# A change to a kernel

A Trainium2 kernel in raw Bass. Each change is traced through the code before it is run; then its result is given, and at the end why.

## The inputs

From the reference program:

~~~python
kernel_name = 'mk_hybrid_d1_jaxref_r8_39ab5f'
~~~

The reference program's inputs, by name, type and shape:

~~~text
L0_attn_a_content: float32 [4, 1024, 128]
L0_attn_a_Wq: float32 [128, 128]
L0_attn_a_Wk: float32 [128, 128]
L0_attn_a_Wv: float32 [128, 128]
L0_attn_b_w_qkv: float32 [384, 128]
L0_attn_b_w_out: float32 [128, 128]
L0_attn_b_b_out: float32 [128]
L0_ffn_router_w: float32 [128, 8]
L0_ffn_expert_bias: float32 [8]
L0_ffn_w1: float32 [8, 128, 128]
L0_ffn_w2: float32 [8, 128, 128]
L0_ffn_w3: float32 [8, 128, 128]
L0_ffn_sw1: float32 [128, 128]
L0_ffn_sw2: float32 [128, 128]
L0_ffn_sw3: float32 [128, 128]
~~~

## The kernel

This version passes the check below. Parts that the changes do not touch are left out, as marked.

~~~python
from contextlib import ExitStack
import numpy as np
import concourse.bass as bass
from concourse import mybir
F32 = mybir.dt.float32
BF16 = mybir.dt.bfloat16
F32R = mybir.dt.float32r
ALU = mybir.AluOpType
ACT = mybir.ActivationFunctionType
AX = mybir.AxisListType
P = 128
B = 4
S = 1024
D = 128
HD = 8
NG = 4
GH = 4
GR = GH * HD
NT = S // P
TILES = B * NT
CHUNK = 512
CT = CHUNK // P
CHUNKS = B * S // CHUNK
HALVES = S // CHUNK
E = 8
NE = E + 1
PRODUCTS = 3
ROWS = PRODUCTS * HD
MAXROW = ROWS
TILE_ROWS = 32
LIMBS = 2
SLOTS = 4
HEADS = NG * GH
EPS = 1e-5
SCALE = float(HD) ** -0.5
DMA = 16
GROUPS = B * NG
UNITS = NT * HALVES * 2
BLOCKS = HALVES * NT
EXPS = BLOCKS * GH
STEPS = GROUPS * UNITS
EXP_HEADS = (2, 3, 0, 1)
FFN_UNITS = HALVES * NE
LAYER_UNITS = B * FFN_UNITS
PROB_SLOTS = 4
E_BANKS = 3
WEIGH_LAG = 2
SUMS_AT = 6
A_LEAD = 44
B_LEAD = 96
B_RATE = 0.9
RELOAD = 10
LOADS = 2 * GH
ONE, TWO = "one bank", "two banks"
RING = {"turn": ONE, "v": ONE, "logits": ONE, "h1": ONE, "y": ONE, "exp": ONE, "oturn": ONE, "omix": ONE,
        "qk": TWO, "scores": TWO, "maxima": TWO, "sums": TWO, "h3": TWO}
class Buffers:
    pass
def heads_of(unit):
    pair = unit % 2
    return 2 * pair, 2 * pair + 1
def tile_half_of(unit):
    return divmod(unit % UNITS // 2, HALVES)
def group_of(n):
    return n // GROUPS, n % GROUPS // NG, n % NG
def masked_after(n):
    return n < GROUPS
# ... lines 68 to 78 left out
def diagonal(blk):
    return masked_after(blk // BLOCKS) and blk % BLOCKS % NT // CT == blk % BLOCKS // NT
def spread(work, first, last):
    out = {}
    for i, item in enumerate(work):
        out.setdefault(first + i * (last - first) // max(len(work), 1), []).append(item)
    return out
def normed(layer, c):
    return [("stats", layer, c), ("apply", layer, c)]
def projected(layer, c):
    uses = 2 if layer == 2 else 1
    return ([("turn", layer, c)] + [("qk", layer, c, use) for use in range(uses)]
            + [("v", layer, c), ("store", layer, c)])
def prepared(layer, c):
    return normed(layer, c) + [("turn", layer, c), ("logits", layer, c)]
def scores_of(unit):
    items = [("scores", unit)]
    if unit % UNITS == 1 and unit % STEPS > 1:
        items.append(("maxima", unit // UNITS - 1))
    if unit % STEPS == STEPS - 1:
        items.append(("maxima", unit // UNITS))
    return items
def attention(layer, lead, rate, side):
    base = layer * GROUPS
    at = {}
    for unit in range(lead, STEPS):
        n = unit // UNITS
        step = int((unit - lead) / rate)
        if n >= SLOTS and rate < 1:
            step = max(step, UNITS * (n - SLOTS + 1) + RELOAD)
        at.setdefault(step, []).append(unit)
    items = []
    for step in range(STEPS):
        blk, part = divmod(step + layer * STEPS, 2)
        n = blk // BLOCKS
        if step % UNITS == 0:
            following = n + SLOTS - 1
            if n > base and following < base + GROUPS:
                items.append(("load", following))
        for unit in at.get(step, ()):
            items += scores_of(unit + layer * STEPS)
        if step % UNITS == SUMS_AT and n > base:
            items.append(("sums", n - 1))
        items += side.get(step, [])
        for k in range(2):
            items.append(("exp", blk, part * 2 + k))
            whole = blk + 1 - WEIGH_LAG - base * BLOCKS
            if part and not k and whole > 0 and whole % NT == 0:
                items.append(("copy", *divmod(whole // NT - 1 + base * HALVES, HALVES)))
        if part and diagonal(blk):
            items.append(("mask", blk))
        if blk >= WEIGH_LAG + base * BLOCKS:
            items.append(("weigh", blk - WEIGH_LAG, part))
    last = (base + GROUPS) * BLOCKS
    for blk in range(last - WEIGH_LAG, last):
        items += [("weigh", blk, 0), ("weigh", blk, 1)]
    items += [("copy", base + GROUPS - 1, HALVES - 1), ("sums", base + GROUPS - 1)]
    return items
def feed_forward(layer, side):
    first = layer // 2 * LAYER_UNITS
    items = [("h1", first), ("h3", first)]
    for k in range(LAYER_UNITS):
        items += side.get(k, [])
        if k + 1 < LAYER_UNITS:
            items += [("h1", first + k + 1), ("h3", first + k + 1)]
        items.append(("y", first + k))
        if layer == 3 and k % NE == NE - 1:
            items.append(("out", k // NE))
    return items
def add_side(side, more):
    for at, items in more.items():
        side.setdefault(at, []).extend(items)
def make_plan():
    plan = []
    for c in range(4):
        plan += normed(0, c) + projected(0, c)
        if c == 1:
            plan += [("load", n) for n in range(SLOTS)] + [("wsplit",)]
    rest = [item for c in range(4, CHUNKS) for item in normed(0, c) + projected(0, c)]
    side = spread(rest, 0, A_LEAD - 4)
    for unit in range(A_LEAD):
        plan += scores_of(unit) + side.get(unit, [])
    side = {}
    for b in range(2):
        for h in range(HALVES):
            add_side(side, spread(prepared(1, b * HALVES + h), (b + 1) * NG * UNITS + SUMS_AT + 4 + 8 * h,
                                  (b + 1) * NG * UNITS + SUMS_AT + 12 + 8 * h))
    add_side(side, {STEPS - 30: [("chain", 1, 0)], STEPS - 20: [("chain", 1, 1)], 60: [("bweights",)]})
    plan += attention(0, A_LEAD, 1.0, side)
    side = {}
    for b in range(2, B):
        at = (b - 1) * FFN_UNITS
        for h in range(HALVES):
            add_side(side, spread(prepared(1, b * HALVES + h), at + 1 + 4 * h, at + 5 + 4 * h))
        add_side(side, {at + 11: [("chain", 1, b)]})
    late = []
    for c in range(CHUNKS):
        work = normed(2, c) + projected(2, c)
        at = (c + 1) * NE + 1
        if at + 6 < LAYER_UNITS:
            add_side(side, spread(work, at, at + 6))
        else:
            late += work
        if c == 1:
            add_side(side, {at + 7: [("load", GROUPS + n) for n in range(SLOTS)]})
    begin = 2 * NE + 14
    for unit in range(B_LEAD):
        at = begin + unit * (LAYER_UNITS - begin) // B_LEAD
        add_side(side, {at: scores_of(unit + STEPS)})
    plan += feed_forward(1, side)
    side = spread(late, 2, 42)
    for b in range(B - 1):
        begin = (b + 1) * NG * UNITS + SUMS_AT + 2
        mixing = [item for h in range(HALVES) for item in (("oturn", b * HALVES + h), ("omix", b * HALVES + h))]
        add_side(side, spread(mixing, begin, begin + 16))
        if b < 2:
            for h in range(HALVES):
                add_side(side, spread(prepared(3, b * HALVES + h), begin + 20 + 8 * h, begin + 28 + 8 * h))
    add_side(side, {STEPS - 30: [("chain", 3, 0)], STEPS - 20: [("chain", 3, 1)]})
    plan += attention(1, B_LEAD, B_RATE, side)
    side = {}
    add_side(side, spread([item for h in range(HALVES) for item in (("oturn", 6 + h), ("omix", 6 + h))], 2, 8))
    for b in range(2, B):
        at = (b - 1) * FFN_UNITS
        for h in range(HALVES):
            add_side(side, spread(prepared(3, b * HALVES + h), at + 1 + 4 * h, at + 5 + 4 * h))
        add_side(side, {at + 11: [("chain", 3, b)]})
    plan += feed_forward(3, side)
    return plan
class Counts:
    def __init__(self, plan):
        self.uses = {ONE: {}, TWO: {}}
        self.kind = {}
        for item in plan:
# ... lines 213 to 217 left out
        self.turns, self.scaled = {}, {}
        for item in plan:
# ... lines 220 to 224 left out
        for item in plan:
# ... lines 226 to 228 left out
    def use(self, *item):
        return self.uses[RING[item[0]]][item]
    def nth(self, *item):
        return self.kind[item[0]][item]
    def readers_of_turn(self, t):
        item = next(item for item, k in self.turns.items() if k == t)
        if item[0] == "oturn":
            return [("omix", item[1])]
        _, layer, c = item
        if layer % 2:
            return [("logits", layer, c)]
        return [("qk", layer, c, 1 if layer == 2 else 0), ("v", layer, c)]
def allocate(nc, ctx):
    m = Buffers()
    def sb(name, shape, dt=F32):
        return ctx.enter_context(nc.sbuf_tensor(name, shape, dt))
# ... lines 245 to 257 left out
    m.stats = sb("stats", [P, 2, CT, 6])
    m.mv = sb("mv", [P, 2, CT, 2])
    m.shifted = sb("shifted", [P, 2, CT])
    m.mean = sb("mean", [P, TILES])
    m.rstd = sb("rstd", [P, TILES])
    m.expo = sb("expo", [P, CT])
    m.xn = sb("xn", [P, 2, CHUNK])
    m.xt = sb("xt", [P, 2, CHUNK])
    m.x_hi, m.x_lo = (sb(name, [P, 2, S], F32R) for name in ("x_hi", "x_lo"))
    m.limbs = sb("limbs", [P, LIMBS, 2 * CHUNK], F32R)
    m.prod_c = sb("prod_c", [P, 2 * CHUNK])
    m.prod_s = sb("prod_s", [P, 2 * CHUNK])
# ... lines 270 to 288 left out
    m.logits = sb("logits", [P, 2, NT, E])
# ... lines 290 to 292 left out
    ps_one = ctx.enter_context(nc.psum_tensor("ps_one", [P, 2, CHUNK], F32))
    ps_two = ctx.enter_context(nc.psum_tensor("ps_two", [P, 2, 2 * CHUNK], F32))
    ps_sum = ctx.enter_context(nc.psum_tensor("ps_sum", [P, 2, CHUNK], F32))
# ... lines 296 to 298 left out
    m.qk_rows = nc.dram_tensor("qk_rows", (B, 2, PRODUCTS, P, S), F32R, kind="Internal").ap()
    return m
def signals(nc, ctx):
    s = Buffers()
    def sem(name):
        return ctx.enter_context(nc.semaphore(name))
    s.x_loaded = [sem(f"x_loaded{b}") for b in range(B)]
    s.a_weights, s.raw_weights, s.b_weights, s.other_weights = (
        sem(f"{k}_weights") for k in ("a", "raw", "b", "other"))
    s.cleared, s.constants, s.w_high, s.w_split = (sem(k) for k in ("cleared", "constants", "w_high", "w_split"))
    s.moments, s.stats_done, s.stats_kept, s.shifted, s.rstd_done, s.xn_done = (
        sem(k) for k in ("moments", "stats_done", "stats_kept", "shifted", "rstd_done", "xn_done"))
    s.filled = {ONE: sem("filled_one"), TWO: sem("filled_two")}
    s.freed = {ONE: sem("freed_one"), TWO: sem("freed_two")}
    s.x_low, s.product, s.rotated, s.high, s.low = (sem(k) for k in ("x_low", "product", "rotated", "high", "low"))
    s.stored = sem("stored")
    s.group_loaded = [sem(f"group_loaded{slot}") for slot in range(SLOTS)]
    s.combined, s.split, s.max_loaded = (sem(k) for k in ("combined", "split", "max_loaded"))
    s.masked, s.weighed, s.acc_copied, s.acc_cleared = (
        sem(k) for k in ("masked", "weighed", "acc_copied", "acc_cleared"))
    s.inverted, s.headed = (sem(k) for k in ("inverted", "headed"))
    s.silu_done, s.added = sem("silu_done"), sem("added")
    s.biased = sem("biased")
    s.step, s.exped, s.gated = (sem(k) for k in ("step", "exped", "gated"))
    s.put = sem("put")
    return s
def tile_cols(tile):
    return slice(tile * D, (tile + 1) * D)
def chunk_cols(c):
    return slice(c * CHUNK, (c + 1) * CHUNK)
def half_slot(c):
    return c // HALVES % 2, slice(c % HALVES * CHUNK, (c % HALVES + 1) * CHUNK)
def ffn_unit(k):
    c, e = divmod(k % LAYER_UNITS, NE)
    return 1 + k // LAYER_UNITS * 2, c, e
def sync_program(sp, m, s, a, out, plan, counts):
    def first_loads():
        def x_load(b):
            sp.dma_start(m.x[:, b * NT * D:(b + 1) * NT * D].rearrange("p (t d) -> p t d", d=D),
                         a["x"][b, :, :].rearrange("(t p) d -> p t d", p=P)).then_inc(s.x_loaded[b], DMA)
        x_load(0)
        for dst, src in ((m.w_q[:, 0, 0, :], a["a_wq"]), (m.w_q[:, 1, 0, :], a["a_wk"]), (m.w_v[:, :], a["a_wv"])):
            sp.dma_start(dst, src).then_inc(s.a_weights, DMA)
        for b in range(1, B):
            x_load(b)
        for n, (routed, shared) in enumerate((("w1", "sw1"), ("w3", "sw3"))):
            sp.dma_start(m.raw_w13[:, n, 0:E, :], a[routed].rearrange("e i o -> i e o")).then_inc(s.raw_weights, DMA)
            sp.dma_start(m.raw_w13[:, n, E, :], a[shared]).then_inc(s.raw_weights, DMA)
        sp.dma_start(m.w2[:, 0:E, :], a["w2"].rearrange("e i o -> i e o")).then_inc(s.other_weights, DMA)
        sp.dma_start(m.w2[:, E, :], a["sw2"]).then_inc(s.other_weights, DMA)
        for dst, src in ((m.w_out[:, :], a["b_wout"]), (m.b_out[:, :], a["b_bias"].partition_broadcast(P)),
                         (m.w_router[:, :], a["router"]), (m.e_bias[:, :], a["e_bias"].partition_broadcast(P))):
            sp.dma_start(dst, src).then_inc(s.other_weights, DMA)
    def b_weights():
        last = ("qk", 0, CHUNKS - 1, 0), ("v", 0, CHUNKS - 1)
        for item in last:
            sp.wait_ge(s.filled[RING[item[0]]], counts.use(*item) + 1)
        for dst, src in ((m.w_q[:, 0, 0, :], a["b_wq"]), (m.w_q[:, 1, 0, :], a["b_wk"]),
                         (m.w_q[:, 0, 1, :], a["b_wq_swapped"]), (m.w_q[:, 1, 1, :], a["b_wk_swapped"]),
                         (m.w_v[:, :], a["b_wv"]), (m.rope[:, :, :], a["rope"])):
            sp.dma_start(dst, src).then_inc(s.b_weights, DMA)
    def store(layer, c):
        b, h = divmod(c, HALVES)
        n = counts.nth("store", layer, c)
        for limb, done in ((0, s.high), (1, s.low)):
            sp.wait_ge(done, n + 1)
            for i, order in enumerate(((0, 0, 1), (0, 1, 0))):
                for row in range(PRODUCTS):
                    if order[row] == limb:
                        sp.dma_start(m.qk_rows[b, i, row, :, h * CHUNK:(h + 1) * CHUNK].bitcast(F32),
                                     m.limbs[:, limb, i * CHUNK:(i + 1) * CHUNK].bitcast(F32)).then_inc(s.stored, DMA)
    def load(n):
        layer, b, g = group_of(n)
        sp.wait_ge(s.stored, DMA * 2 * PRODUCTS * (counts.nth("store", layer * 2, b * HALVES + 1) + 1))
        if n >= SLOTS:
            last = ("exp", (n - SLOTS + 1) * BLOCKS - 1, GH - 1)
            sp.wait_ge(s.filled[ONE], counts.use(*last) + 1)
        for i, dst in enumerate((m.qx, m.kx)):
            for h in range(GH):
                sp.dma_start(dst[TILE_ROWS * h:TILE_ROWS * h + ROWS, n % SLOTS, :].bitcast(F32),
                             m.qk_rows[b, i, :, g * GR + h:(g + 1) * GR:GH, :].bitcast(F32)
                             ).then_inc(s.group_loaded[n % SLOTS], DMA)
    def load_maxima(n):
        for limb in range(LIMBS):
            sp.wait_ge(s.split, LIMBS * n + limb + 1)
            for h in range(GH):
                row = TILE_ROWS * h + MAXROW + limb
                sp.dma_start(m.qx[row:row + 1, n % SLOTS, :].bitcast(F32).rearrange("p (t q) -> p t q", q=P),
                             m.mlimbs[h * NT:(h + 1) * NT, limb, :].bitcast(F32)).then_inc(s.max_loaded, DMA)
    def store_out(c):
        b, h = divmod(c, HALVES)
        sp.wait_ge(s.added, counts.scaled[("y", LAYER_UNITS + (c + 1) * NE - 1)] + 1)
        rows = out[b, h * CHUNK:(h + 1) * CHUNK, :].rearrange("(t p) d -> p t d", p=P)
        sp.dma_start(rows, m.x[:, chunk_cols(c)].rearrange("p (t d) -> p t d", d=D)).then_inc(s.put, DMA)
    first_loads()
    for kind, *of in plan:
# ... lines 395 to 402 left out
        elif kind == "out":
            store_out(*of)
    sp.wait_ge(s.put, DMA * CHUNKS)
    sp.wait_ge(s.a_weights, DMA * 3)
    sp.wait_ge(s.b_weights, DMA * 6)
    sp.wait_ge(s.raw_weights, DMA * 4)
    sp.wait_ge(s.other_weights, DMA * 6)
def pool_program(pool, m, s, plan, counts):
    def clear():
# ... lines 412 to 426 left out
    def split_weights():
        pool.wait_ge(s.raw_weights, DMA * 4)
        for n in range(2):
            pool.tensor_scalar(m.w_hi[:, n, :, :], m.raw_w13[:, n, :, :], 1.0, 0.0, ALU.mult, ALU.add
                               ).then_inc(s.w_high, 1)
            pool.wait_ge(s.w_high, n + 1)
            pool.tensor_tensor(m.w_lo[:, n, :, :], m.raw_w13[:, n, :, :], m.w_hi[:, n, :, :].bitcast(F32),
                               ALU.subtract).then_inc(s.w_split, 1)
    def deviations(layer, c):
        i = counts.nth("stats", layer, c)
        pool.wait_ge(s.stats_kept, i + 1)
        if i >= 2:
            pool.wait_ge(s.rstd_done, i - 1)
        pool.tensor_scalar(m.shifted[:, i % 2, :], m.mv[:, i % 2, :, 1], EPS, 0.0, ALU.add, ALU.add
                           ).then_inc(s.shifted, 1)
        pool.wait_ge(s.shifted, i + 1)
        pool.tensor_tensor(m.rstd[:, c * CT:(c + 1) * CT], m.shifted[:, i % 2, :], m.expo[:, :], ALU.pow
                           ).then_inc(s.rstd_done, 1)
    def apply(layer, c):
        i = counts.nth("apply", layer, c)
        pool.wait_ge(s.rstd_done, counts.nth("stats", layer, c) + 1)
        if i >= 2:
            turned = [item for item in counts.turns if item[0] == "turn"][i - 2]
            pool.wait_ge(s.filled[ONE], counts.use(*turned) + 1)
        for t in range(CT):
            tile = c * CT + t
            last = pool.tensor_scalar(m.xn[:, i % 2, t * P:(t + 1) * P], m.x[:, tile_cols(tile)],
                                      m.mean[:, tile:tile + 1], m.rstd[:, tile:tile + 1], ALU.subtract, ALU.mult)
        last.then_inc(s.xn_done, 1)
    def low_of_x(layer, c):
        slot, cols = half_slot(c)
        t = counts.turns[("turn", layer, c)]
        pool.wait_ge(s.freed[ONE], counts.use("turn", layer, c) + 1)
        pool.tensor_tensor(m.x_lo[:, slot, cols], m.xt[:, t % 2, :], m.x_hi[:, slot, cols].bitcast(F32),
                           ALU.subtract).then_inc(s.x_low, 1)
    def rotate(layer, c):
        pool.wait_ge(s.product, c + 1)
        pool.tensor_tensor(m.prod_c[:, :], m.prod_c[:, :], m.prod_s[:, :], ALU.add).then_inc(s.rotated, 1)
        n = counts.nth("store", layer, c)
        pool.wait_ge(s.high, n + 1)
        pool.tensor_tensor(m.limbs[:, 1, :], m.prod_c[:, :], m.limbs[:, 0, :].bitcast(F32), ALU.subtract
                           ).then_inc(s.low, 1)
    def split_max(n):
        pool.wait_ge(s.freed[TWO], counts.use("maxima", n) + 1)
        if n:
            pool.wait_ge(s.max_loaded, DMA * LIMBS * GH * n)
        pool.tensor_scalar(m.mlimbs[:, 0, :], m.turned_max[:, :], 1.0, 0.0, ALU.mult, ALU.add).then_inc(s.split, 1)
        pool.wait_ge(s.split, LIMBS * n + 1)
        pool.tensor_tensor(m.mlimbs[:, 1, :], m.turned_max[:, :], m.mlimbs[:, 0, :].bitcast(F32), ALU.subtract
                           ).then_inc(s.split, 1)
    def mask(blk):
        d = counts.nth("mask", blk)
        pool.wait_ge(s.freed[ONE], counts.use("exp", blk, GH - 1) + 1)
        if d >= 2:
            earlier = [item for item in counts.kind["mask"]][d - 2][1]
            pool.wait_ge(s.weighed, earlier + 1)
        at = blk % CT * P
        pool.tensor_tensor(m.pdiag[:, d % 2, :, :], m.probs[:, blk % PROB_SLOTS, :, at:at + P],
                           m.causal[:, :].unsqueeze(1).to_broadcast([P, GH, P]), ALU.mult).then_inc(s.masked, 1)
    def add_heads(n):
        _, b, g = group_of(n)
        cols = m.x[:, b * NT * D:(b + 1) * NT * D].rearrange("p (t d) -> p t d", t=NT)[:, :, g * GR:(g + 1) * GR]
        pool.wait_ge(s.freed[TWO], counts.use("sums", n) + 1)
        pool.tensor_tensor(cols, cols, m.heads[:, :, :, :].rearrange("p t h d -> p t (h d)"), ALU.add
                           ).then_inc(s.headed, 1)
    def add_scaled(item, c):
        i = counts.scaled[item]
        x = m.x[:, chunk_cols(c)]
        pool.wait_ge(s.freed[ONE], counts.use(*item) + 1)
        if i:
            pool.wait_ge(s.added, i)
        pool.tensor_tensor(x, x, m.scaled[:, i % 2, :], ALU.add).then_inc(s.added, 1)
    def add_bias(c):
        x = m.x[:, chunk_cols(c)].rearrange("p (t d) -> p t d", d=D)
        pool.wait_ge(s.added, counts.scaled[("y", (c + 1) * NE - 1)] + 1)
        pool.wait_ge(s.other_weights, DMA * 6)
        pool.wait_ge(s.xn_done, counts.nth("apply", 2, c) + 1)
        pool.wait_ge(s.stats_kept, counts.nth("stats", 2, c) + 1)
        pool.tensor_tensor(x, x, m.b_out[:, :].unsqueeze(1).to_broadcast([P, CT, D]), ALU.add).then_inc(s.biased, 1)
    clear()
    for item in plan:
        kind, *of = item
        if kind == "wsplit":
            split_weights()
        elif kind == "stats":
            deviations(*of)
        elif kind == "apply":
            apply(*of)
            if of[0] == 2:
                add_bias(of[1])
        elif kind == "turn" and of[0] % 2:
            low_of_x(*of)
        elif kind == "qk" and of[2] == 1:
            rotate(*of[:2])
        elif kind == "maxima":
            split_max(*of)
        elif kind == "mask":
            mask(*of)
        elif kind == "sums" and masked_after(of[0]):
            add_heads(*of)
# ... lines 527 to 531 left out
def scalar_program(act, m, s, plan, counts):
    def take(item):
        count = counts.use(*item)
        act.wait_ge(s.filled[ONE], count + 1)
        return m.one[count % E_BANKS]
    def turn(item):
        bank = take(item)
        t = counts.turns[item]
        if t >= 2:
            for reader in counts.readers_of_turn(t - 2):
                act.wait_ge(s.filled[RING[reader[0]]], counts.use(*reader) + 1)
            done = [k for k in counts.turns if k[0] == "turn" and k[1] % 2 and counts.turns[k] <= t - 2]
            if done:
                act.wait_ge(s.x_low, len(done))
        if item[0] == "oturn" or item[1] % 2 == 0:
            act.activation(m.xt[:, t % 2, :], bank, ACT.Copy).then_inc(s.freed[ONE], 1)
            return
        layer, c = item[1:]
        act.activation(m.xt[:, t % 2, :], bank, ACT.Copy)
        slot, cols = half_slot(c)
        before = layer // 2 * LAYER_UNITS + (c // HALVES - 1) * FFN_UNITS - 1
        if before >= 0:
            act.wait_ge(s.filled[TWO], counts.use("h3", before) + 1)
        act.activation(m.x_hi[:, slot, cols], bank, ACT.Copy).then_inc(s.freed[ONE], 1)
    def high_limb(layer, c, use):
        n = counts.nth("store", layer, c)
        if n:
            act.wait_ge(s.stored, DMA * 2 * PRODUCTS * n)
        if layer == 0:
            count = counts.use("qk", layer, c, use)
            act.wait_ge(s.filled[TWO], count + 1)
            source = m.two[count % 2]
        else:
            act.wait_ge(s.rotated, c + 1)
            source = m.prod_c[:, :]
        act.activation(m.limbs[:, 0, :], source, ACT.Copy).then_inc(s.high, 1)
    def values(layer, c):
        bank = take(("v", layer, c)).rearrange("p (t n d h) -> p t n h d", t=CT, n=NG, h=GH)
        act.wait_ge(s.constants, 1)
        if layer == 2:
            act.wait_ge(s.weighed, GROUPS * BLOCKS)
        for n in range(NG):
            last = act.activation(m.vg[:, c * CT:(c + 1) * CT, n * GH:(n + 1) * GH, 0:HD], bank[:, :, n, :, :], ACT.Copy)
        last.then_inc(s.freed[ONE], 1)
# ... lines 576 to 584 left out
    def copy_sums(n, half):
        act.wait_ge(s.weighed, BLOCKS * n + NT * (half + 1))
        if n:
            act.wait_ge(s.filled[TWO], counts.use("sums", n - 1) + 1)
        act.activation(m.sums[:, half * CHUNK:(half + 1) * CHUNK], m.acc, ACT.Copy).then_inc(s.acc_copied, 1)
    def keep_logits(layer, c):
        bank = take(("logits", layer, c))
        b, h = divmod(c, HALVES)
        chains = [item for item in counts.kind["chain"] if item[2] % 2 == b % 2 and
                  counts.nth(*item) < counts.nth("chain", layer, b)]
        if chains:
            act.wait_ge(s.gated, counts.nth(*chains[-1]) + 1)
        act.activation(m.logits[:, b % 2, h * CT:(h + 1) * CT, :].rearrange("p t e -> p (t e)"), bank[:, 0:CT * E],
                       ACT.Copy).then_inc(s.freed[ONE], 1)
    def chain_exp(layer, b):
        i = counts.nth("chain", layer, b)
        act.wait_ge(s.step, CHAIN * i + 2)
        act.activation(m.room[:, 0, :, :], m.room[:, 0, :, :], ACT.Exp).then_inc(s.exped, 1)
    def gate_silu(k):
        bank = take(("h1", k))
        if k >= 2:
            act.wait_ge(s.freed[TWO], counts.use("h3", k - 2) + 1)
        act.activation(m.silu[:, k % 2, :], bank, ACT.Silu).then_inc(s.silu_done, 1)
        act.wait_ge(s.silu_done, k + 1)
        act.sem_inc(s.freed[ONE], 1)
    def scale(item):
        bank = take(item)
        layer, c, e = ffn_unit(item[1])
        i = counts.scaled[item]
        act.wait_ge(s.gated, counts.nth("chain", layer, c // HALVES) + 1)
        act.wait_ge(s.constants, 1)
        if i >= 2:
# ... lines 617 to 621 left out
    def mixed(item):
        bank = take(item)
        i = counts.scaled[item]
        if i >= 2:
            act.wait_ge(s.added, i - 1)
        act.activation(m.scaled[:, i % 2, :], bank, ACT.Copy).then_inc(s.freed[ONE], 1)
    for item in plan:
        kind, *of = item
        if kind in ("turn", "oturn"):
            turn(item)
        elif kind == "qk" and of[2] == (1 if of[0] == 2 else 0):
            high_limb(*of)
        elif kind == "v":
            values(*of)
        elif kind == "exp":
            exponent(*of)
        elif kind == "copy":
            copy_sums(*of)
# ... lines 640 to 649 left out
CHAIN = 19
def vector_program(dve, m, s, plan, counts):
    def take(item):
        count = counts.use(*item)
        dve.wait_ge(s.filled[TWO], count + 1)
        return m.two[count % 2]
    def statistics(layer, c):
        i = counts.nth("stats", layer, c)
        b = c // HALVES
        if layer == 0:
            dve.wait_ge(s.x_loaded[b], DMA)
        elif layer == 1:
            dve.wait_ge(s.headed, (b + 1) * NG)
        elif layer == 2:
            dve.wait_ge(s.added, counts.scaled[("y", (c + 1) * NE - 1)] + 1)
        else:
            dve.wait_ge(s.added, counts.scaled[("omix", c)] + 1)
        if i >= 2:
            dve.wait_ge(s.rstd_done, i - 1)
        for t in range(CT):
            dve.bn_stats(m.stats[:, i % 2, t, :], m.x[:, tile_cols(c * CT + t)]).then_inc(s.moments, 1)
        dve.wait_ge(s.moments, (i + 1) * CT)
        for t in range(CT):
            dve.bn_aggr(m.mv[:, i % 2, t, :], m.stats[:, i % 2, t, :]).then_inc(s.stats_done, 1)
        dve.wait_ge(s.stats_done, (i + 1) * CT)
        applied = [item for item in counts.kind["apply"] if item[2] == c and item[1] < layer]
        if applied:
            dve.wait_ge(s.xn_done, counts.nth(*applied[-1]) + 1)
        dve.tensor_copy(m.mean[:, c * CT:(c + 1) * CT], m.mv[:, i % 2, :, 0]).then_inc(s.stats_kept, 1)
    def low_limb(layer, c):
        ps = take(("qk", layer, c, 0))
        dve.wait_ge(s.high, counts.nth("store", layer, c) + 1)
        dve.tensor_tensor(m.limbs[:, 1, :], ps, m.limbs[:, 0, :].bitcast(F32), ALU.subtract).then_inc(s.low, 1)
        dve.wait_ge(s.low, counts.nth("store", layer, c) + 1)
        dve.sem_inc(s.freed[TWO], 1)
    def rope_product(layer, c, use):
        ps = take(("qk", layer, c, use))
        dve.wait_ge(s.b_weights, DMA * 6)
        n = counts.nth("store", layer, c)
        if c and use == 0:
            dve.wait_ge(s.low, n)
        if c and use:
            dve.wait_ge(s.rotated, c)
        h = c % HALVES
        table = m.rope[:, use, h * CHUNK:(h + 1) * CHUNK].unsqueeze(1).to_broadcast([P, 2, CHUNK])
        dst = m.prod_s if use else m.prod_c
        dve.tensor_tensor(dst[:, :].rearrange("p (i n) -> p i n", i=2), ps.rearrange("p (i n) -> p i n", i=2), table,
                          ALU.mult).then_inc(s.freed[TWO], 1)
        if use:
            dve.wait_ge(s.freed[TWO], counts.use("qk", layer, c, use) + 1)
            dve.sem_inc(s.product, 1)
    def take_max(unit):
        ps = take(("scores", unit))
        i, half = tile_half_of(unit)
        first = heads_of(unit)[0] * NT + i
        dve.tensor_reduce(m.negmax[:, unit // UNITS % 2, half, first:first + NT + 1:NT],
                          ps.rearrange("p (h k) -> p h k", h=2), AX.X, ALU.max, negate=True
                          ).then_inc(s.freed[TWO], 1)
    def combine(n):
        last = counts.use("scores", (n + 1) * UNITS - 1)
        dve.wait_ge(s.freed[TWO], last + 1)
        if n:
            dve.wait_ge(s.split, LIMBS * n)
        dve.tensor_tensor(m.lowest[:, :], m.negmax[:, n % 2, 0, :], m.negmax[:, n % 2, 1, :], ALU.min
                          ).then_inc(s.combined, 1)
    def copy_max(n):
        ps = take(("maxima", n))
        dve.tensor_copy(m.turned_max[:, :], ps[0:GH * NT, 0:P]).then_inc(s.freed[TWO], 1)
    def finish(n):
        ps = take(("sums", n))
        _, b, g = group_of(n)
        src = ps.rearrange("p (t h r) -> p t h r", t=NT, h=GH)
        dve.reciprocal(m.recip[:, :, :, :], src[:, :, :, HD:HD + 1]).then_inc(s.inverted, 1)
        dve.wait_ge(s.inverted, n + 1)
        if masked_after(n):
            if n:
                dve.wait_ge(s.headed, n)
            dst = m.heads[:, :, :, :]
        else:
            if b >= 2:
                dve.wait_ge(s.filled[ONE], counts.use("oturn", (b - 2) * HALVES + 1) + 1)
            dst = m.attn[:, b % 2, :].rearrange("p (t n h d) -> p t n h d", t=NT, n=NG, h=GH)[:, :, g, :, :]
        dve.tensor_tensor(dst, src[:, :, :, 0:HD], m.recip[:, :, :, :].to_broadcast([P, NT, GH, HD]), ALU.mult
                          ).then_inc(s.freed[TWO], 1)
    def gated_hidden(k):
        ps = take(("h3", k))
        dve.wait_ge(s.silu_done, k + 1)
        if k >= 2:
            dve.wait_ge(s.filled[ONE], counts.use("y", k - 2) + 1)
        dve.tensor_tensor(m.hid[:, k % 2, :], m.silu[:, k % 2, :], ps[:, 0:CHUNK], ALU.mult).then_inc(s.freed[TWO], 1)
    def chain(layer, b):
        i = counts.nth("chain", layer, b)
        logits = m.logits[:, b % 2, :, :]
        prob, sel, eq, hot, sel2, hot2 = (m.room[:, n, :, :] for n in range(6))
        small, rank = m.small, m.rank[:, :, :]
        done = [CHAIN * i]
        def wide(k):
            return small[:, k, :].unsqueeze(2).to_broadcast([P, NT, E])
        def then(ins):
            done[0] += 1
            ins.then_inc(s.step, 1)
            dve.wait_ge(s.step, done[0])
        last = ("logits", layer, b * HALVES + 1)
        dve.wait_ge(s.freed[ONE], counts.use(*last) + 1)
# ... lines 754 to 773 left out
        dve.sem_inc(s.gated, 1)
    dve.memset(m.acc, 0.0).then_inc(s.acc_cleared, 1)
    for item in plan:
        kind, *of = item
        if kind == "stats":
            statistics(*of)
        elif kind == "qk":
            if of[0] == 0:
                low_limb(*of[:2])
            else:
                rope_product(*of)
        elif kind == "scores":
            take_max(*of)
        elif kind == "maxima":
            combine(*of)
            copy_max(*of)
        elif kind == "sums":
            finish(*of)
        elif kind == "h3":
            gated_hidden(*of)
        elif kind == "chain":
            chain(*of)
def tensor_program(pe, m, s, plan, counts):
    def bank_of(item):
        count = counts.use(*item)
        if count >= E_BANKS:
            pe.wait_ge(s.freed[ONE], count - E_BANKS + 1)
        return m.one[count % E_BANKS]
    def slot_of(item):
        count = counts.use(*item)
        if count >= 2:
            pe.wait_ge(s.freed[TWO], count - 1)
        return m.two[count % 2]
    def turn(layer, c):
        i = counts.nth("apply", layer, c)
        pe.wait_ge(s.xn_done, i + 1)
        bank = bank_of(("turn", layer, c))
        for t in range(CT):
            last = pe.transpose(bank[:, t * P:(t + 1) * P], m.xn[:, i % 2, t * P:(t + 1) * P], m.ident[:, :])
        last.then_inc(s.filled[ONE], 1)
    def turn_heads(c):
        b, h = divmod(c, HALVES)
        pe.wait_ge(s.freed[TWO], counts.use("sums", GROUPS + (b + 1) * NG - 1) + 1)
        bank = bank_of(("oturn", c))
        for t in range(CT):
            tile = h * CT + t
            last = pe.transpose(bank[:, t * P:(t + 1) * P], m.attn[:, b % 2, tile * D:(tile + 1) * D], m.ident[:, :])
        last.then_inc(s.filled[ONE], 1)
    def queries_keys(layer, c, use):
        t = counts.turns[("turn", layer, c)]
        pe.wait_ge(s.freed[ONE], counts.use("turn", layer, c) + 1)
        pe.wait_ge(s.b_weights if layer else s.a_weights, DMA * (6 if layer else 3))
        slot = slot_of(("qk", layer, c, use))
        for i in range(2):
            last = pe.matmul(slot[:, i * CHUNK:(i + 1) * CHUNK], m.w_q[:, i, use, :], m.xt[:, t % 2, :],
                             start=True, stop=True)
        last.then_inc(s.filled[TWO], 1)
    def values(layer, c):
        t = counts.turns[("turn", layer, c)]
        bank = bank_of(("v", layer, c))
        for k in range(CT):
            last = pe.matmul(bank[:, k * D:(k + 1) * D], m.xt[:, t % 2, k * P:(k + 1) * P], m.w_v[:, :],
                             start=True, stop=True, skip_group_check=True)
        last.then_inc(s.filled[ONE], 1)
# ... lines 838 to 850 left out
    def turn_max(n):
        pe.wait_ge(s.combined, n + 1)
        slot = slot_of(("maxima", n))
        pe.transpose(slot[0:GH * NT, 0:P], m.lowest[:, :], m.ident[:, :]).then_inc(s.filled[TWO], 1)
    def turn_sums(n):
        pe.wait_ge(s.acc_copied, HALVES * (n + 1))
        slot = slot_of(("sums", n))
        for t in range(NT):
            last = pe.transpose(slot[:, t * P:(t + 1) * P], m.sums[:, t * P:(t + 1) * P], m.ident[:, :])
        last.then_inc(s.filled[TWO], 1)
# ... lines 861 to 863 left out
        rows = slice(TILE_ROWS * h, TILE_ROWS * h + MAXROW + LIMBS)
# ... lines 865 to 879 left out
        for k, (kind, q0, q1) in enumerate(pieces_of(n, j, half, part)):
# ... lines 881 to 900 left out
    def hidden(k, w, dst):
        layer, c, e = ffn_unit(k)
        slot, cols = half_slot(c)
        x_hi, x_lo = m.x_hi[:, slot, cols], m.x_lo[:, slot, cols]
        for i, (weights, x) in enumerate(((m.w_hi, x_hi), (m.w_hi, x_lo), (m.w_lo, x_hi))):
            last = pe.matmul(dst, weights[:, w, e, :], x, start=i == 0, stop=i == 2)
        return last
    def first_hidden(k):
        layer, c, e = ffn_unit(k)
        pe.wait_ge(s.x_low, counts.nth("logits", layer, c) + 1)
        pe.wait_ge(s.w_split, 2)
        hidden(k, 0, bank_of(("h1", k))).then_inc(s.filled[ONE], 1)
    def second_hidden(k):
        hidden(k, 1, slot_of(("h3", k))[:, 0:CHUNK]).then_inc(s.filled[TWO], 1)
# ... lines 915 to 923 left out
    def mix_heads(c):
        t = counts.turns[("oturn", c)]
        pe.wait_ge(s.freed[ONE], counts.use("oturn", c) + 1)
        bank = bank_of(("omix", c))
        for k in range(CT):
            last = pe.matmul(bank[:, k * D:(k + 1) * D], m.xt[:, t % 2, k * P:(k + 1) * P], m.w_out[:, :],
                             start=True, stop=True, skip_group_check=True)
        last.then_inc(s.filled[ONE], 1)
# ... lines 932 to 962 left out
    plan = make_plan()
    counts = Counts(plan)
# ... lines 965 to 969 left out
        def _(sp):
            sync_program(sp, m, s, a, out, plan, counts)
        @block.gpsimd
        def _(pool):
            pool_program(pool, m, s, plan, counts)
        @block.scalar
        def _(act):
            scalar_program(act, m, s, plan, counts)
        @block.vector
        def _(dve):
            vector_program(dve, m, s, plan, counts)
        @block.tensor
        def _(pe):
            tensor_program(pe, m, s, plan, counts)
# ... lines 984 to 998 left out
def _rope_tables():
    half = HD // 2
    inv = (1.0 / 10000.0 ** (np.arange(0, HD, 2, dtype=np.float32) / np.float32(HD))).astype(np.float32)
    angle = (np.arange(S, dtype=np.float32)[:, None] * inv[None, :]).astype(np.float32).astype(np.float64)
    cos, sin = np.cos(angle).T, np.sin(angle).T
    rows = np.stack([np.concatenate([cos, cos]), np.concatenate([-sin, sin])])
    rows = np.broadcast_to(rows[:, None, :, None, :], (2, NG, 2 * half, GH, S)).reshape(2, P, S)
    return np.ascontiguousarray(rows.transpose(1, 0, 2)).astype(np.float32)
def kernel(**inputs):
# ... lines 1008 to 1012 left out
    args = {k[3:]: nc.dram_tensor(k, v.shape, F32, kind="ExternalInput").ap() for k, v in arrays.items()}
    out = nc.dram_tensor("out_dram", (B, S, D), F32, kind="ExternalOutput").ap()
# ... lines 1015 to 1018 left out
~~~

## The check

Each version is built for the chip and then run in the instruction-level simulator with its race detector on. The run must end, and the outputs must be finite and agree with the reference within bounds. A version can fail by a data race, a semaphore race, a deadlock, NaN or inf, wrong values, a read of memory that it has not written, or a refusal by the build. The simulator fills memory that was never written with NaN and refuses most reads of bytes that still belong to an earlier tile. The race detector takes semaphore waits and drains, with what follows from them, as order. Queue order serves between TensorE's matmuls and transposes, except in the row-tile case below; on another engine it does not order a compute instruction's write after an earlier compute instruction's read, whatever the distance. It also counts as data races, when nothing orders them, two engines on one PSUM bank and 32-partition quadrant, reads included; two matmuls from different row tiles of one tiling mode into one bank and quadrant; and two Pool instructions in which different Q7 cores both read or both write the same 16 partitions, the cores being counted from each operand's start partition. A wait on an engine's compute instruction covers its earlier compute instructions. Most reads of SBUF or PSUM bytes last written under another tensor's name are refused, padding included.

## Change 1, to the kernel above

~~~diff
--- before.py
+++ after.py
@@ -51,6 +51,7 @@
 B_RATE = 0.9
 RELOAD = 10
 LOADS = 2 * GH
+STORES = 3
 ONE, TWO = "one bank", "two banks"
 RING = {"turn": ONE, "v": ONE, "logits": ONE, "h1": ONE, "y": ONE, "exp": ONE, "oturn": ONE, "omix": ONE,
         "qk": TWO, "scores": TWO, "maxima": TWO, "sums": TWO, "h3": TWO}
@@ -83,20 +84,29 @@
     for i, item in enumerate(work):
         out.setdefault(first + i * (last - first) // max(len(work), 1), []).append(item)
     return out
-def normed(layer, c):
-    return [("stats", layer, c), ("apply", layer, c)]
-def projected(layer, c):
-    uses = 2 if layer == 2 else 1
-    return ([("turn", layer, c)] + [("qk", layer, c, use) for use in range(uses)]
-            + [("v", layer, c), ("store", layer, c)])
-def prepared(layer, c):
-    return normed(layer, c) + [("turn", layer, c), ("logits", layer, c)]
+def staged(at, *stages):
+    out = {}
+    for later, item in stages:
+        out.setdefault(at + later, []).append(item)
+    return out
+def projected_a(c):
+    return [("stats", 0, c), ("apply", 0, c), ("turn", 0, c), ("qk", 0, c, 0), ("high", 0, c), ("low", 0, c),
+            ("v", 0, c), ("store", 0, c)]
+def projected_b(c, at, pace):
+    stages = (("stats", 2, c), ("apply", 2, c), None, ("turn", 2, c), ("qk", 2, c, 0), ("qk", 2, c, 1),
+              ("rotate", 2, c), ("v", 2, c), ("high", 2, c), ("low", 2, c), ("store", 2, c))
+    return staged(at, *((int(k * pace), item) for k, item in enumerate(stages) if item))
+def prepared(layer, c, at, pace):
+    stages = (("stats", layer, c), ("apply", layer, c), None, None, ("turn", layer, c), None, ("logits", layer, c))
+    return staged(at, *((int(k * pace), item) for k, item in enumerate(stages) if item))
+def mixed_heads(c, at):
+    return staged(at, (0, ("oturn", c)), (3, ("omix", c)))
 def scores_of(unit):
     items = [("scores", unit)]
     if unit % UNITS == 1 and unit % STEPS > 1:
         items.append(("maxima", unit // UNITS - 1))
-    if unit % STEPS == STEPS - 1:
-        items.append(("maxima", unit // UNITS))
+    if unit % UNITS == UNITS - 1:
+        items.append(("combine", unit // UNITS))
     return items
 def attention(layer, lead, rate, side):
     base = layer * GROUPS
@@ -107,6 +117,7 @@
         if n >= SLOTS and rate < 1:
             step = max(step, UNITS * (n - SLOTS + 1) + RELOAD)
         at.setdefault(step, []).append(unit)
+    add_side(side, {max(at) + 1: [("maxima", base + GROUPS - 1)]})
     items = []
     for step in range(STEPS):
         blk, part = divmod(step + layer * STEPS, 2)
@@ -150,59 +161,61 @@
         side.setdefault(at, []).extend(items)
 def make_plan():
     plan = []
-    for c in range(4):
-        plan += normed(0, c) + projected(0, c)
-        if c == 1:
-            plan += [("load", n) for n in range(SLOTS)] + [("wsplit",)]
-    rest = [item for c in range(4, CHUNKS) for item in normed(0, c) + projected(0, c)]
-    side = spread(rest, 0, A_LEAD - 4)
+    for c in range(2):
+        plan += projected_a(c)
+    plan += [("load", 0)]
+    rest = [("load", 1)]
+    for c in range(2, CHUNKS):
+        rest += projected_a(c)
+        rest += {2: [("load", 2)], 3: [("load", 3), ("wsplit",)]}.get(c, [])
+    side = spread(rest, 1, A_LEAD - 4)
     for unit in range(A_LEAD):
         plan += scores_of(unit) + side.get(unit, [])
-    side = {}
+    side = {60: [("bweights",)]}
     for b in range(2):
         for h in range(HALVES):
-            add_side(side, spread(prepared(1, b * HALVES + h), (b + 1) * NG * UNITS + SUMS_AT + 4 + 8 * h,
-                                  (b + 1) * NG * UNITS + SUMS_AT + 12 + 8 * h))
-    add_side(side, {STEPS - 30: [("chain", 1, 0)], STEPS - 20: [("chain", 1, 1)], 60: [("bweights",)]})
+            add_side(side, prepared(1, b * HALVES + h, (b + 1) * NG * UNITS + SUMS_AT + 5 + 4 * h, 2))
+    add_side(side, {STEPS - 30: [("chain", 1, 0)], STEPS - 20: [("chain", 1, 1)]})
     plan += attention(0, A_LEAD, 1.0, side)
     side = {}
     for b in range(2, B):
-        at = (b - 1) * FFN_UNITS
+        at = (b - 2) * FFN_UNITS
         for h in range(HALVES):
-            add_side(side, spread(prepared(1, b * HALVES + h), at + 1 + 4 * h, at + 5 + 4 * h))
-        add_side(side, {at + 11: [("chain", 1, b)]})
+            add_side(side, prepared(1, b * HALVES + h, at + 1 + 4 * h, 0.7))
+        add_side(side, {at + 12: [("chain", 1, b)]})
     late = []
     for c in range(CHUNKS):
-        work = normed(2, c) + projected(2, c)
         at = (c + 1) * NE + 1
-        if at + 6 < LAYER_UNITS:
-            add_side(side, spread(work, at, at + 6))
+        if at + 9 < LAYER_UNITS:
+            add_side(side, projected_b(c, at, 0.8))
         else:
-            late += work
+            late.append(c)
         if c == 1:
-            add_side(side, {at + 7: [("load", GROUPS + n) for n in range(SLOTS)]})
+            add_side(side, {at + 9: [("load", GROUPS + n) for n in range(SLOTS)]})
     begin = 2 * NE + 14
     for unit in range(B_LEAD):
         at = begin + unit * (LAYER_UNITS - begin) // B_LEAD
         add_side(side, {at: scores_of(unit + STEPS)})
     plan += feed_forward(1, side)
-    side = spread(late, 2, 42)
+    side = {}
+    for i, c in enumerate(late):
+        add_side(side, projected_b(c, 4 + 20 * i, 2))
     for b in range(B - 1):
-        begin = (b + 1) * NG * UNITS + SUMS_AT + 2
-        mixing = [item for h in range(HALVES) for item in (("oturn", b * HALVES + h), ("omix", b * HALVES + h))]
-        add_side(side, spread(mixing, begin, begin + 16))
-        if b < 2:
-            for h in range(HALVES):
-                add_side(side, spread(prepared(3, b * HALVES + h), begin + 20 + 8 * h, begin + 28 + 8 * h))
+        begin = (b + 1) * NG * UNITS + SUMS_AT + 4
+        for h in range(HALVES):
+            add_side(side, mixed_heads(b * HALVES + h, begin + 2 * h))
+            if b < 2:
+                add_side(side, prepared(3, b * HALVES + h, begin + 10 + 4 * h, 2))
     add_side(side, {STEPS - 30: [("chain", 3, 0)], STEPS - 20: [("chain", 3, 1)]})
     plan += attention(1, B_LEAD, B_RATE, side)
     side = {}
-    add_side(side, spread([item for h in range(HALVES) for item in (("oturn", 6 + h), ("omix", 6 + h))], 2, 8))
+    for h in range(HALVES):
+        add_side(side, mixed_heads(6 + h, 2 + h))
     for b in range(2, B):
-        at = (b - 1) * FFN_UNITS
+        at = (b - 2) * FFN_UNITS + (8 if b == 3 else 0)
         for h in range(HALVES):
-            add_side(side, spread(prepared(3, b * HALVES + h), at + 1 + 4 * h, at + 5 + 4 * h))
-        add_side(side, {at + 11: [("chain", 3, b)]})
+            add_side(side, prepared(3, b * HALVES + h, at + 1 + 4 * h, 0.7))
+        add_side(side, {at + 12: [("chain", 3, b)]})
     plan += feed_forward(3, side)
     return plan
 class Counts:
@@ -326,8 +339,14 @@
     return slice(tile * D, (tile + 1) * D)
 def chunk_cols(c):
     return slice(c * CHUNK, (c + 1) * CHUNK)
+def limb_slot(m, layer, c):
+    if layer == 0 and c % 2:
+        return tuple(buf[:, :].bitcast(F32R) for buf in (m.prod_c, m.prod_s))
+    return m.limbs[:, 0, :], m.limbs[:, 1, :]
 def half_slot(c):
     return c // HALVES % 2, slice(c % HALVES * CHUNK, (c % HALVES + 1) * CHUNK)
+def early(layer, c):
+    return layer == 0 and c < 4
 def ffn_unit(k):
     c, e = divmod(k % LAYER_UNITS, NE)
     return 1 + k // LAYER_UNITS * 2, c, e
@@ -336,7 +355,10 @@
         def x_load(b):
             sp.dma_start(m.x[:, b * NT * D:(b + 1) * NT * D].rearrange("p (t d) -> p t d", d=D),
                          a["x"][b, :, :].rearrange("(t p) d -> p t d", p=P)).then_inc(s.x_loaded[b], DMA)
-        x_load(0)
+        for h in range(HALVES):
+            sp.dma_start(m.x[:, chunk_cols(h)].rearrange("p (t d) -> p t d", d=D),
+                         a["x"][0, h * CHUNK:(h + 1) * CHUNK, :].rearrange("(t p) d -> p t d", p=P)
+                         ).then_inc(s.x_loaded[0], DMA)
         for dst, src in ((m.w_q[:, 0, 0, :], a["a_wq"]), (m.w_q[:, 1, 0, :], a["a_wk"]), (m.w_v[:, :], a["a_wv"])):
             sp.dma_start(dst, src).then_inc(s.a_weights, DMA)
         for b in range(1, B):
@@ -360,16 +382,16 @@
     def store(layer, c):
         b, h = divmod(c, HALVES)
         n = counts.nth("store", layer, c)
-        for limb, done in ((0, s.high), (1, s.low)):
-            sp.wait_ge(done, n + 1)
-            for i, order in enumerate(((0, 0, 1), (0, 1, 0))):
-                for row in range(PRODUCTS):
-                    if order[row] == limb:
-                        sp.dma_start(m.qk_rows[b, i, row, :, h * CHUNK:(h + 1) * CHUNK].bitcast(F32),
-                                     m.limbs[:, limb, i * CHUNK:(i + 1) * CHUNK].bitcast(F32)).then_inc(s.stored, DMA)
+        rows = m.qk_rows[b].rearrange("c r p s -> (c r) p s")[:, :, h * CHUNK:(h + 1) * CHUNK].bitcast(F32)
+        high, low = (limb.bitcast(F32).rearrange("p (c s) -> p c s", c=2) for limb in limb_slot(m, layer, c))
+        sp.wait_ge(s.high, n + 1)
+        for r in (slice(0, 4, 3), slice(1, 6, 4)):
+            sp.dma_start(rows[r].rearrange("k p s -> p k s"), high).then_inc(s.stored, DMA)
+        sp.wait_ge(s.low, n + 1)
+        sp.dma_start(rows[2:5:2].rearrange("k p s -> p k s"), low).then_inc(s.stored, DMA)
     def load(n):
         layer, b, g = group_of(n)
-        sp.wait_ge(s.stored, DMA * 2 * PRODUCTS * (counts.nth("store", layer * 2, b * HALVES + 1) + 1))
+        sp.wait_ge(s.stored, DMA * STORES * (counts.nth("store", layer * 2, b * HALVES + 1) + 1))
         if n >= SLOTS:
             last = ("exp", (n - SLOTS + 1) * BLOCKS - 1, GH - 1)
             sp.wait_ge(s.filled[ONE], counts.use(*last) + 1)
@@ -462,6 +484,7 @@
     def rotate(layer, c):
         pool.wait_ge(s.product, c + 1)
         pool.tensor_tensor(m.prod_c[:, :], m.prod_c[:, :], m.prod_s[:, :], ALU.add).then_inc(s.rotated, 1)
+    def low_limb(layer, c):
         n = counts.nth("store", layer, c)
         pool.wait_ge(s.high, n + 1)
         pool.tensor_tensor(m.limbs[:, 1, :], m.prod_c[:, :], m.limbs[:, 0, :].bitcast(F32), ALU.subtract
@@ -510,14 +533,16 @@
             split_weights()
         elif kind == "stats":
             deviations(*of)
-        elif kind == "apply":
+        elif kind == "apply" and not early(*of):
             apply(*of)
             if of[0] == 2:
                 add_bias(of[1])
         elif kind == "turn" and of[0] % 2:
             low_of_x(*of)
-        elif kind == "qk" and of[2] == 1:
-            rotate(*of[:2])
+        elif kind == "rotate":
+            rotate(*of)
+        elif kind == "low" and of[0] == 2:
+            low_limb(*of)
         elif kind == "maxima":
             split_max(*of)
         elif kind == "mask":
@@ -553,18 +578,19 @@
         if before >= 0:
             act.wait_ge(s.filled[TWO], counts.use("h3", before) + 1)
         act.activation(m.x_hi[:, slot, cols], bank, ACT.Copy).then_inc(s.freed[ONE], 1)
-    def high_limb(layer, c, use):
+    def high_limb(layer, c):
         n = counts.nth("store", layer, c)
-        if n:
-            act.wait_ge(s.stored, DMA * 2 * PRODUCTS * n)
+        held = n - 2 if layer == 0 else n - 1
+        if held >= 0:
+            act.wait_ge(s.stored, DMA * STORES * (held + 1))
         if layer == 0:
-            count = counts.use("qk", layer, c, use)
+            count = counts.use("qk", layer, c, 0)
             act.wait_ge(s.filled[TWO], count + 1)
             source = m.two[count % 2]
         else:
             act.wait_ge(s.rotated, c + 1)
             source = m.prod_c[:, :]
-        act.activation(m.limbs[:, 0, :], source, ACT.Copy).then_inc(s.high, 1)
+        act.activation(limb_slot(m, layer, c)[0], source, ACT.Copy).then_inc(s.high, 1)
     def values(layer, c):
         bank = take(("v", layer, c)).rearrange("p (t n d h) -> p t n h d", t=CT, n=NG, h=GH)
         act.wait_ge(s.constants, 1)
@@ -629,7 +655,7 @@
         kind, *of = item
         if kind in ("turn", "oturn"):
             turn(item)
-        elif kind == "qk" and of[2] == (1 if of[0] == 2 else 0):
+        elif kind == "high":
             high_limb(*of)
         elif kind == "v":
             values(*of)
@@ -657,7 +683,7 @@
         i = counts.nth("stats", layer, c)
         b = c // HALVES
         if layer == 0:
-            dve.wait_ge(s.x_loaded[b], DMA)
+            dve.wait_ge(s.x_loaded[b], DMA * (1 + c % HALVES) if b == 0 else DMA)
         elif layer == 1:
             dve.wait_ge(s.headed, (b + 1) * NG)
         elif layer == 2:
@@ -679,15 +705,18 @@
     def low_limb(layer, c):
         ps = take(("qk", layer, c, 0))
         dve.wait_ge(s.high, counts.nth("store", layer, c) + 1)
-        dve.tensor_tensor(m.limbs[:, 1, :], ps, m.limbs[:, 0, :].bitcast(F32), ALU.subtract).then_inc(s.low, 1)
+        high, low = limb_slot(m, layer, c)
+        dve.tensor_tensor(low, ps, high.bitcast(F32), ALU.subtract).then_inc(s.low, 1)
         dve.wait_ge(s.low, counts.nth("store", layer, c) + 1)
         dve.sem_inc(s.freed[TWO], 1)
     def rope_product(layer, c, use):
         ps = take(("qk", layer, c, use))
         dve.wait_ge(s.b_weights, DMA * 6)
         n = counts.nth("store", layer, c)
-        if c and use == 0:
+        if use == 0:
             dve.wait_ge(s.low, n)
+            if c == 0:
+                dve.wait_ge(s.stored, DMA * STORES * n)
         if c and use:
             dve.wait_ge(s.rotated, c)
         h = c % HALVES
@@ -712,6 +741,17 @@
             dve.wait_ge(s.split, LIMBS * n)
         dve.tensor_tensor(m.lowest[:, :], m.negmax[:, n % 2, 0, :], m.negmax[:, n % 2, 1, :], ALU.min
                           ).then_inc(s.combined, 1)
+    def apply(layer, c):
+        i = counts.nth("apply", layer, c)
+        dve.wait_ge(s.rstd_done, counts.nth("stats", layer, c) + 1)
+        if i >= 2:
+            turned = [item for item in counts.turns if item[0] == "turn"][i - 2]
+            dve.wait_ge(s.filled[ONE], counts.use(*turned) + 1)
+        for t in range(CT):
+            tile = c * CT + t
+            last = dve.tensor_scalar(m.xn[:, i % 2, t * P:(t + 1) * P], m.x[:, tile_cols(tile)],
+                                     m.mean[:, tile:tile + 1], m.rstd[:, tile:tile + 1], ALU.subtract, ALU.mult)
+        last.then_inc(s.xn_done, 1)
     def copy_max(n):
         ps = take(("maxima", n))
         dve.tensor_copy(m.turned_max[:, :], ps[0:GH * NT, 0:P]).then_inc(s.freed[TWO], 1)
@@ -777,15 +817,17 @@
         kind, *of = item
         if kind == "stats":
             statistics(*of)
-        elif kind == "qk":
-            if of[0] == 0:
-                low_limb(*of[:2])
-            else:
-                rope_product(*of)
+        elif kind == "apply" and early(*of):
+            apply(*of)
+        elif kind == "low" and of[0] == 0:
+            low_limb(*of)
+        elif kind == "qk" and of[0] == 2:
+            rope_product(*of)
         elif kind == "scores":
             take_max(*of)
+        elif kind == "combine":
+            combine(*of)
         elif kind == "maxima":
-            combine(*of)
             copy_max(*of)
         elif kind == "sums":
             finish(*of)
~~~

### Trace

1. The hunks, in diff order.
- `STORES = 3` sets the number of DMAs per store.
- The plan helpers become staged. `high`, `low`, `rotate` and `combine` become separate plan items, and one `maxima` moves to `max(at) + 1`.
- `make_plan` puts chunks 2..7 of layer 0 between score units, and side work is re-timed.
- `limb_slot` sends odd layer-0 chunks to `prod_c`/`prod_s`. `early` marks chunks 0..3 of layer 0.
- `x_load(0)` becomes two DMAs, both on `x_loaded[0]`.
- `store` issues three DMAs on `stored`, and `load` waits on the new total.
- Pool: `apply` is skipped for early chunks, and `rotate` and `low_limb` are split.
- ACT: `high_limb` waits `stored` with `held = n - 2` in layer 0.
- DVE: `x_loaded` thresholds of 16 and 32 for b = 0, a changed `low_limb`, `rope_product` waits, a new `apply`, and `combine` apart from `copy_max`.

2. Store shapes. `m.qk_rows[b]` becomes six rows. `slice(0, 4, 3)` is rows 0 and 3, `slice(1, 6, 4)` is rows 1 and 5, and `2:5:2` is rows 2 and 4. The old orders (0,0,1) and (0,1,0) put high in rows 0, 1, 3, 5 and low in 2, 4. The rows agree. Each DMA has P first on both sides after the rearrange, and the middle size is 2. The SBUF partition stays in dim 0. Three DMAs match `STORES`.

3. First x loads. Two transfers are issued back to back, with no wait between them, each with `.then_inc(s.x_loaded[0], DMA)`. DVE `statistics(0, 0)` waits for 16 × (1 + 0) = 16, and chunk 1 waits for 32. Can 16 be reached without the h = 0 transfer? Both are in flight together. The Trainium skill's DMA page says completion is not FIFO per issuing engine, and that two in-flight DMAs on one semaphore can satisfy a wait meant for the first, because the second's early engine completions fill the count. Nothing else orders the first transfer before `dve.bn_stats(..., m.x[:, tile_cols(0)])`. The old code had one DMA per semaphore `x_loaded[b]`, so 16 was the full total. The new wait for 16 can be met by either transfer's increments. This is open and real. The wait for 32 at chunk 1 is the full total and is sound.

4. `stored` in layer 0. Old: high n waited for 6n DMAs, and store n could be issued only after high n, so the count awaited was everything issued. New: high 2 has held = 0 and waits for 16 × 3 = 48. By then ACT has done high 1, so SP may have issued the two high DMAs of store 1 alongside the low DMA of store 0. Two high DMAs of store 0 plus one of store 1 also make 48. The low DMA of store 0 might still be reading `m.limbs[:, 1, :]`, which DVE `low_limb(0, 2)` rewrites. SP's wait for 96 in `load(0)` comes after store 1 and gates only SP; ACT high 2 is not behind it. For later chunks, from high 4's wait for 144 on, this is a second ambiguous wait of the same kind.

5. Bank release order. `rest` holds 1 + 6·8 + 1 + 2 = 52 items, and item i lands at 1 + i·39//52. For chunk 2: qk is i = 4, unit 4; high is i = 5, unit 4; low is i = 6, unit 5. `scores_of(5)` precedes unit 5's side work. TWO counts are: qk of chunks 0 and 1 = 0, 1; scores 0..4 = 2..6; qk of chunk 2 = 7; scores 5 = 8; scores 6 = 9. DVE now frees in the order scores 5, then low.

6. Does PE see that inversion? After scores 4, `freed[TWO]` is 7. The reduce of scores 5 makes it 8. PE `slot_of` for scores 6 needs count − 1 = 8 and writes `m.two[1]`, the slot of qk 7. DVE `low_limb(0, 2)` reads `ps` from that same slot only after scores 5, and its release would be 9. So PE can overwrite qk's result during or before the subtraction, and ACT's high read has no order against PE either. The body that issues scores is left out, but the plan count and `slot_of` leave no other release value. This is a data race on PSUM, following from the printed plan.

7. Layer 2 qk. `rope_product` still frees at the `qk` item itself, so its order is plan order. For c = 0 it waits `s.low` ≥ 8 and `stored` ≥ 16·24, everything issued in layer 0. This covers `prod_c`/`prod_s` as limb buffers. Later, `use == 0` waits for low n, and Pool's low follows high, so both reads of `prod_c` are over. This closes.

8. `apply` on DVE for early chunks. It waits `rstd_done`, which follows Pool's pow. `m.mean` was written by DVE's own `tensor_copy` with `stats_kept`. Pool waits `stats_kept` before its pow, so the `rstd_done` wait carries that order back. The `xn` slot wait on `filled[ONE]` of turn i − 2 is kept. `xn_done` moves from DVE to Pool at apply 4. Is Pool's increment 5 ordered behind DVE's 4? Pool apply 4 waits `filled[ONE]` only for turn 2, so apply 3's increment is covered through `rstd_done` of stats 4 only: DVE issues apply 3 before the stats of chunk 4, and `stats_kept` covers its earlier instructions. This closes.

9. `combine` waits `freed[TWO]` ≥ last + 1. At unit 31, side items whose qk is still unreleased lower the total, but a DVE wait on its own later increment would then hang. For chunk 6, i = 36 + 2 = 38 is its qk if load 2, load 3 and `wsplit` are counted: chunk 2 is i = 1..8, load 2 is 9, chunk 3 is 10..17, loads and `wsplit` are 18..20, chunk 4 is 21..28, chunk 5 is 29..36, chunk 6 is 37..44. Its qk is i = 40 → unit 31, behind `combine`. Chunk 5's low is i = 34 → 26. No release is outstanding, so this closes.

10. Weighing. The wait of step 3 comes first, at the first statistics, and can be met by either of two unordered DMA increments on every schedule. Step 4 repeats the kind. Step 6 is a certain but later PSUM race, which would be named first only if the detector accepted partial DMA counts. The old code's separate semaphore per x load, group slot and full-total waits fit a strict reading. A semaphore race at `x_loaded[0]` is the forecast, with a data race the next likeliest.

Verdict before the run: it fails with a semaphore race (chance of passing: 3 in 100).

### Result

The version failed with a semaphore race.

~~~text
SemaphoreRace: DVE (I-9409) waits for semaphore $100 x_loaded0 >= 16, which can be met by SP (I-52) (incremented it to 16) and also by SP (I-53) (incremented it to 32): on hardware the wait may pass after either.
~~~

## Trying a fix

Step 3 found it: SP I-52 and I-53 are the two `x_load` halves on `x_loaded0`, and DVE I-9409 waits for 16. Each half needs its own semaphore. Step 4's slip is mended likewise, with one `stored` semaphore per store parity, and step 6's by releasing at `qk`.

~~~diff
--- before.py
+++ after.py
@@ -180,5 +180,5 @@
     side = {}
     for b in range(2, B):
-        at = (b - 2) * FFN_UNITS
+        at = (b - 1) * FFN_UNITS
         for h in range(HALVES):
             add_side(side, prepared(1, b * HALVES + h, at + 1 + 4 * h, 0.7))
@@ -213,5 +213,5 @@
         add_side(side, mixed_heads(6 + h, 2 + h))
     for b in range(2, B):
-        at = (b - 2) * FFN_UNITS + (8 if b == 3 else 0)
+        at = (b - 1) * FFN_UNITS
         for h in range(HALVES):
             add_side(side, prepared(3, b * HALVES + h, at + 1 + 4 * h, 0.7))
@@ -316,5 +316,5 @@
     def sem(name):
         return ctx.enter_context(nc.semaphore(name))
-    s.x_loaded = [sem(f"x_loaded{b}") for b in range(B)]
+    s.x_loaded = [sem(f"x_loaded{b}") for b in range(B + 1)]
     s.a_weights, s.raw_weights, s.b_weights, s.other_weights = (
         sem(f"{k}_weights") for k in ("a", "raw", "b", "other"))
@@ -325,5 +325,5 @@
     s.freed = {ONE: sem("freed_one"), TWO: sem("freed_two")}
     s.x_low, s.product, s.rotated, s.high, s.low = (sem(k) for k in ("x_low", "product", "rotated", "high", "low"))
-    s.stored = sem("stored")
+    s.stored = [sem(f"stored{k}") for k in range(2)]
     s.group_loaded = [sem(f"group_loaded{slot}") for slot in range(SLOTS)]
     s.combined, s.split, s.max_loaded = (sem(k) for k in ("combined", "split", "max_loaded"))
@@ -359,5 +359,5 @@
             sp.dma_start(m.x[:, chunk_cols(h)].rearrange("p (t d) -> p t d", d=D),
                          a["x"][0, h * CHUNK:(h + 1) * CHUNK, :].rearrange("(t p) d -> p t d", p=P)
-                         ).then_inc(s.x_loaded[0], DMA)
+                         ).then_inc(s.x_loaded[h * B], DMA)
         for dst, src in ((m.w_q[:, 0, 0, :], a["a_wq"]), (m.w_q[:, 1, 0, :], a["a_wk"]), (m.w_v[:, :], a["a_wv"])):
             sp.dma_start(dst, src).then_inc(s.a_weights, DMA)
@@ -387,10 +387,12 @@
         sp.wait_ge(s.high, n + 1)
         for r in (slice(0, 4, 3), slice(1, 6, 4)):
-            sp.dma_start(rows[r].rearrange("k p s -> p k s"), high).then_inc(s.stored, DMA)
+            sp.dma_start(rows[r].rearrange("k p s -> p k s"), high).then_inc(s.stored[n % 2], DMA)
         sp.wait_ge(s.low, n + 1)
-        sp.dma_start(rows[2:5:2].rearrange("k p s -> p k s"), low).then_inc(s.stored, DMA)
+        sp.dma_start(rows[2:5:2].rearrange("k p s -> p k s"), low).then_inc(s.stored[n % 2], DMA)
     def load(n):
         layer, b, g = group_of(n)
-        sp.wait_ge(s.stored, DMA * STORES * (counts.nth("store", layer * 2, b * HALVES + 1) + 1))
+        done = counts.nth("store", layer * 2, b * HALVES + 1) + 1
+        for stored in s.stored:
+            sp.wait_ge(stored, DMA * STORES * (done // 2))
         if n >= SLOTS:
             last = ("exp", (n - SLOTS + 1) * BLOCKS - 1, GH - 1)
@@ -583,5 +585,5 @@
         held = n - 2 if layer == 0 else n - 1
         if held >= 0:
-            act.wait_ge(s.stored, DMA * STORES * (held + 1))
+            act.wait_ge(s.stored[held % 2], DMA * STORES * (held // 2 + 1))
         if layer == 0:
             count = counts.use("qk", layer, c, 0)
@@ -684,5 +686,5 @@
         b = c // HALVES
         if layer == 0:
-            dve.wait_ge(s.x_loaded[b], DMA * (1 + c % HALVES) if b == 0 else DMA)
+            dve.wait_ge(s.x_loaded[B if c == 1 else b], DMA)
         elif layer == 1:
             dve.wait_ge(s.headed, (b + 1) * NG)
@@ -717,5 +719,6 @@
             dve.wait_ge(s.low, n)
             if c == 0:
-                dve.wait_ge(s.stored, DMA * STORES * n)
+                for stored in s.stored:
+                    dve.wait_ge(stored, DMA * STORES * (n // 2))
         if c and use:
             dve.wait_ge(s.rotated, c)
@@ -820,6 +823,6 @@
         elif kind == "apply" and early(*of):
             apply(*of)
-        elif kind == "low" and of[0] == 0:
-            low_limb(*of)
+        elif kind == "qk" and of[0] == 0:
+            low_limb(*of[:2])
         elif kind == "qk" and of[0] == 2:
             rope_product(*of)
~~~

Each x half now has a full total, and each store parity is chained through `high_limb`. Releasing at `qk` also undoes a deadlock: chunk 6's qk sits at unit 30, its low at 31 behind `combine(0)`. A second deadlock is mended: in both feed-forward layers ACT's `turn` for chunk 4 stood at unit 3 yet waited for h3 17 of its layer, so `b - 1` returns. Three semaphores are added. Left-out lines and the other staged timings remain the risk. Chance of passing: 77 in 100.

The patched version passed the check.

The check passes, so `x_loaded[0]` is no longer ambiguous, though the patched version was not run on a chip. Each wait on an x half now counts a full total: that cures the fault. The waits on `stored` do not all do so: `load(2)` waits for 48 on `stored[0]` after store 2 is issued, which is safe because `high_limb` orders store 2 after those 48. No run tested the other hunks alone. Given up: the earlier `(b - 2)` preparation in both feed-forward layers and DVE's later layer-0 `low`; the layer-0 `low` items stay in the plan, now idle on DVE. "Three semaphores are added" is false: two net.

## Why change 1 failed

The rule is in the message and in the Trainium skill's DMA page: transfers finish on up to 16 engines independently, so two in flight on one semaphore can fill a count meant for the first. Before the change, one DMA per `x_loaded[b]` made 16 the full total. By the same page a chip would be harmed: statistics could read columns of `m.x` that have not landed. This was not run on a chip.

The trace in hindsight. The forecast was right. Step 3 decided it, by the true cause.

Step 9 is false: "loads and `wsplit` are 18..20". They are two items, 18 and 19, so chunk 6 is 36..43. "Its qk is i = 40 → unit 31" should be i = 39, 1 + 1521//52 = unit 30. "i = 34 → 26" should be i = 33, unit 25. "No release is outstanding" fails too: chunk 6's `low` is i = 41, unit 31, behind `combine`. That wait needs the release of chunk 6's qk, which DVE makes only later: a hang, not run.

Step 6 stands by the printed code, unless the left-out scores body waits for more; it was not run. Step 4's "ACT high 2 is not behind it" is likely false, and with it that the wait for 48 is ambiguous: both fail if the left-out scores body waits for its group's load. TensorE issues chunk 2's qk after scores 0..4, which read what `load(0)` brings, and `load(0)` waits for 96. Both ACT's high 2 and DVE's low of chunk 2 wait for that qk in `filled[TWO]`, so stores 0 and 1 have ended before either writes. The data hazard is open from high 4: its wait for 144 can be met with store 2's low DMA in flight, by the high DMAs of store 3.

The trace also passes over the re-timed `(b - 2) * FFN_UNITS`. With it ACT's `turn` of chunk 4 waits for h3 17 of its layer, and slots for the h3s before that one come free only after SiLUs that ACT issues later: a hang by the printed lines, not run. The patched version removes step 4's doubt with one `stored` semaphore per parity, step 6's race and step 9's hang by running DVE's `low_limb` at `qk`, and this last hang by returning to `(b - 1)`.

To carry over. When several DMAs share one semaphore, check each wait below the full total that the engine's earlier waits do not already show met: every increment that it does not count must be ordered after the wait or after the increments that it counts. When a bank's release moves to a later plan item, recount the waits on that release count, on the releasing engine and on the engine that refills the bank. When work is moved earlier in a plan, check that nothing it waits for depends on work that its own engine now does later.
